# A change to a kernel

A Trainium2 kernel in raw Bass. Each change is traced through the code before it is run; then its result is given, and at the end why.

## The inputs

The reference program's inputs, by name, type and shape:

~~~text
x: float32 [16, 64, 256]
ctx_2048: float32 [16, 64, 256]
mask_BxS2_bk0: bool [16, 64]
L0_attn_Wq: float32 [256, 256]
L0_attn_Wk: float32 [256, 256]
L0_attn_Wv: float32 [256, 256]
L0_attn_Wo: float32 [256, 256]
L0_ffn_w_router: float32 [8, 256]
L0_ffn_wg: float32 [8, 640, 256]
L0_ffn_wu: float32 [8, 640, 256]
L0_ffn_wd: float32 [8, 256, 640]
L0_ffn_sg: float32 [2, 640, 256]
L0_ffn_su: float32 [2, 640, 256]
L0_ffn_sd: float32 [2, 256, 640]
L1_attn_Wq: float32 [256, 256]
L1_attn_Wk: float32 [256, 64]
L1_attn_Wv: float32 [256, 64]
L1_attn_Wo: float32 [256, 256]
L1_attn_lam: float32 [16]
L1_ffn_router_w: float32 [16, 256]
L1_ffn_expert_bias: float32 [16]
L1_ffn_gate_proj: float32 [16, 256, 224]
L1_ffn_up_proj: float32 [16, 256, 224]
L1_ffn_down_proj: float32 [16, 224, 256]
~~~

## The kernel

This version passes the check below. Parts that the changes do not touch are left out, as marked.

~~~python
from contextlib import ExitStack
import numpy as np
import concourse.bass as bass
from concourse import mybir
F32 = mybir.dt.float32
F32R = mybir.dt.float32r
BF16 = mybir.dt.bfloat16
U8 = mybir.dt.uint8
ALU = mybir.AluOpType
ACT = mybir.ActivationFunctionType
AX = mybir.AxisListType.X
P = 128
BATCH, SEQ, D = 16, 64, 256
# ... lines 14 to 16 left out
B2 = P // SEQ
HEADS, HD = 16, 16
PAIRS = HEADS // 2
CH = HEADS // C
KV = 4
JP = 2
# ... lines 23 to 29 left out
HALVES, HT = 2, TOKENS // 2
SHARED_CHUNKS = SHARED0 * I0 // P
# ... lines 32 to 37 left out
BLOCKS1 = FIXED1 + MORE1
# ... lines 39 to 59 left out
        self.eng, self.sem, self.per_round = eng, sem, per_round
    def start(self, i, n=0):
        self.base, self.n = i * self.per_round, n
    def done(self, ins):
        ins.then_inc(self.sem, 1)
        self.n += 1
    def wait(self):
        self.eng.wait_ge(self.sem, self.base + self.n)
    def end(self):
        assert self.n == self.per_round, (self.n, self.per_round)
def bc(ap, axis, n):
    ap = ap.unsqueeze(axis)
    shape = list(ap.shape)
    shape[axis] = n
    return ap.broadcast_to(shape)
def decoder_kernel(nc, x, consts, routing, w_attn0, ctx_rows, ctx_cols, ctx_lhs, blank_values, mask, w_shared0, w_routed0, w_attn1, lam, bias1, w_ffn1,
                   out, ctx_dram, blank_ctx, rows0_dram, y0_dram, rows1_dram, y1_dram):
    with ExitStack() as whole:
        X = whole.enter_context(nc.sbuf_tensor("X", [P, TILES, D], F32))
        K = whole.enter_context(nc.sbuf_tensor("K", [P, K_ALL], F32))
        KR = whole.enter_context(nc.sbuf_tensor("KR", [P, R_ALL], F32))
        ps = whole.enter_context(nc.psum_tensor("ps", [P, 8, 512], F32))
        dest0 = whole.enter_context(nc.sbuf_tensor("dest0", [P, TOP0, TILES], mybir.dt.int32))
        wk0 = whole.enter_context(nc.sbuf_tensor("wk0", [P, TOP0, TILES], F32))
        with nc.sbuf_tensor("XN", [P, TILES, D], F32) as XN, \
# ... lines 85 to 106 left out
def attention0(nc, x, consts, routing, w_attn, ctx_rows, ctx_cols, mask, X, XN, xh, xl, K, KR, ps, logits, rows_dram,
# ... lines 108 to 110 left out
    with ctx:
        def sb(name, shape, dt=F32):
            return ctx.enter_context(nc.sbuf_tensor("a_" + name, shape, dt))
        def slots(name, shape, dt=F32):
            return [sb(f"{name}{s}", shape, dt) for s in range(2)]
        def sem(name):
            semaphores.append(nc.alloc_semaphore("a_" + name))
            return semaphores[-1]
# ... lines 119 to 135 left out
        xn = slots("xn", [P, D])
        xn1 = slots("xn1", [P, D])
        xT = slots("xT", [P, C, P])
# ... lines 139 to 144 left out
        mx = slots("mx", [P, HEADS])
# ... lines 146 to 185 left out
        shifted = sem("shifted")
        exp_ready = sem("exp_ready")
# ... lines 188 to 209 left out
        ident = K[:, K_ID:K_ID + P]
# ... lines 211 to 213 left out
        def bank(s, n):
# ... lines 215 to 291 left out
        def _(dve):
# ... lines 293 to 295 left out
            def set_masks():
                nc.vector.tensor_copy(idb[:], ident)
                nc.vector.tensor_copy(causal[:], K[:, K_CAUSAL:K_CAUSAL + SEQ]).then_inc(causal_set, 1)
                dve.wait_ge(mask_loaded, 16 * (1 + B2))
# ... lines 300 to 304 left out
                dve.wait_ge(maskf_set, 1 + B2)
                nc.vector.tensor_scalar(maskneg[:], maskf[:], 1.0, -NEG, ALU.subtract, ALU.mult).then_inc(masks_set, 1)
# ... lines 307 to 334 left out
            def place_k(t, c):
# ... lines 336 to 340 left out
                nc.vector.tensor_tensor(
                    Kbd[s][:, c].rearrange("p b (h k) -> p b h k", h=CH), bc(kT[:, c], 2, CH),
                    bc(bc(K[:, K_H16:K_H16 + CH], 1, B2), 3, SEQ), ALU.mult).then_inc(k_placed, 1)
            def shift(t, c):
                if t is None:
                    return
                s, part = t % 2, slice(c * CH, (c + 1) * CH)
                dve.wait_ge(scored, t * C + c + 1)
                sc = bank(s, 1 + c).rearrange("p (h k) -> p h k", k=SEQ)
                step.done(nc.vector.tensor_reduce(mx[s][:, part], sc, AX, ALU.max))
                step.wait()
                nc.vector.tensor_tensor(e[s][:, part], sc, bc(mx[s][:, part], 2, SEQ), ALU.subtract).then_inc(shifted, 1)
            def row_sums(t, c):
# ... lines 354 to 356 left out
                dve.wait_ge(exp_ready, t * C + c + 1)
# ... lines 358 to 360 left out
            def add_attention(t):
# ... lines 362 to 364 left out
                nc.vector.tensor_tensor(X[:, t, :], bank(t % 2, 0)[:, 0:D], X[:, t, :], ALU.add).then_inc(x_added, 1)
                dve.wait_ge(x_added, t + 1)
                normalise(t, 1)
            def x_shift(t):
# ... lines 369 to 377 left out
                nc.vector.tensor_reduce(xm[s][:, 0:1], xs[s][:], AX, ALU.max, negate=True).then_inc(x_max_ready, 1)
# ... lines 379 to 394 left out
            def low_part(t):
# ... lines 396 to 398 left out
                nc.vector.tensor_tensor(xl[:, :, bass.ds(t * P, P)], xT1[t % 2][:], xh[:, :, bass.ds(t * P, P)].bitcast(F32),
                                        ALU.subtract).then_inc(low_ready, 1)
# ... lines 401 to 418 left out
        def _(act):
            act.wait_ge(half_set, 1)
            nc.scalar.activation(spare[:], half[:], ACT.Exp)
            def apply_norm(t, k):
# ... lines 423 to 426 left out
                to = (xn[s][:], xn1[s][:], XN[:, t, :])[k]
                nc.scalar.activation(to, X[:, t, :], ACT.Identity, bias=shift_by[k][s][:], scale=rstd[k][s][:]).then_inc(xn_ready[k], 1)
            def keep_xT(t, k):
                if t is None:
                    return
                s = t % 2
                act.wait_ge(xn_turned[k], t + 1)
                if k == 1 and t >= 2:
                    act.wait_ge(low_ready, t - 1)
                at = (bank(s, 0)[:, 0:D], side(s)[:, 0:D], side(s)[:, D:2 * D])[k]
                to = xT[s] if k == 0 else xT1[s]
                nc.scalar.copy(to[:], at.rearrange("p (c t) -> p c t", c=C)).then_inc(xT_ready[k], 1)
# ... lines 439 to 448 left out
            def keep_qT(t):
# ... lines 450 to 453 left out
                nc.scalar.copy(qT[s][:], bank(s, 0)[:, 0:D].rearrange("p (c t) -> p c t", c=C)).then_inc(qT_ready, 1)
            def exps(t, c):
                if t is None:
                    return
                s, part = t % 2, slice(c * CH, (c + 1) * CH)
                act.wait_ge(shifted, t * C + c + 1)
                nc.scalar.activation(e[s][:, part], e[s][:, part], ACT.Exp, scale=float(HD) ** -0.5).then_inc(exp_ready, 1)
            def keep_pT(t, h):
# ... lines 462 to 465 left out
                nc.scalar.copy(PT[s][:, 4 * h:4 * h + 4, :], bank(s, h).rearrange("p (h q) -> p h q", h=4)).then_inc(pT_ready[h], 1)
            def keep_aT(t):
# ... lines 468 to 471 left out
                nc.scalar.copy(aT[s][:], bank(s, 2)[:, 0:D].rearrange("p (c t) -> p c t", c=C)).then_inc(aT_ready, 1)
            def x_exps(t):
# ... lines 474 to 477 left out
                nc.scalar.activation(xs[s][:], xs[s][:], ACT.Exp, bias=xm[s][:, 0:1], accum_out=xm[s][:, 1:2]).then_inc(x_exp_ready, 1)
# ... lines 479 to 515 left out
        def _(pe):
            def turn_xn(t, k):
# ... lines 518 to 526 left out
                for c in range(C):
                    of = (xn[s], xn1[s], XN[:, t])[k][:, c * P:(c + 1) * P]
# ... lines 529 to 617 left out
            def x_turn_probs(t):
# ... lines 619 to 621 left out
                nc.tensor.transpose(side(t % 2)[:, D + P:2 * D], xp[t % 2][:], ident).then_inc(x_pT_turned, 1)
# ... lines 623 to 677 left out
def routed_experts(nc, tag, w_shared, w_routed, rows_dram, y_dram, X, XN, xh, xl, K, KR, ps, logits, dest, wk, raw, w_loaded,
# ... lines 679 to 681 left out
    UNITS = HALVES * SHARED_CHUNKS
    LEAD, LAG = 2, 2
    W_SLOTS, H_SLOTS = W_SLOTS0, 4
# ... lines 685 to 688 left out
    R_SLOTS, X_SLOTS = 3, 6
# ... lines 690 to 696 left out
    with ctx:
        def sb(name, shape, dt=F32):
            return ctx.enter_context(nc.sbuf_tensor(f"{tag}_{name}", shape, dt))
        def sem(name):
            semaphores.append(nc.alloc_semaphore(f"{tag}_{name}"))
            return semaphores[-1]
# ... lines 703 to 717 left out
        after = sb("after", [P, BLOCKS0, E0])
# ... lines 719 to 724 left out
        eb = sb("eb", [P, BLOCKS0], mybir.dt.int32)
# ... lines 726 to 736 left out
        xT = [sb(f"xT{n}", [P, C, P]) for n in range(2)]
# ... lines 738 to 785 left out
        ident = K[:, K_ID:K_ID + P]
# ... lines 787 to 847 left out
        def _(act):
# ... lines 849 to 866 left out
            nc.scalar.activation(scores[:], logits[:], ACT.Exp, scale=-1.0).then_inc(sig_ready, 1)
# ... lines 868 to 880 left out
            act.wait_ge(down_done, UNITS)
# ... lines 882 to 896 left out
        def _(dve):
            def split(j):
                dve.wait_ge(wh_ready, j + 1)
                nc.vector.tensor_tensor(wl[j % W_SLOTS][:], raw[j % W_SLOTS][:], wh[j % W_SLOTS][:].bitcast(F32),
                                        ALU.subtract).then_inc(wl_ready, 1)
            def low_h(u):
                dve.wait_ge(hh_ready, u + 1)
                nc.vector.tensor_tensor(hl[u % H_SLOTS][:], h[u % H_SLOTS][:], hh[u % H_SLOTS][:].bitcast(F32),
                                        ALU.subtract).then_inc(hl_ready, 1)
# ... lines 906 to 1013 left out
            def keep_x(b):
# ... lines 1015 to 1017 left out
                nc.vector.tensor_copy(xT[b % 2][:].rearrange("p c t -> p (c t)"), ps[:, 6 if b else 1, 0:D]).then_inc(x_kept, 1)
# ... lines 1019 to 1023 left out
            def low_ctx(n):
                dve.wait_ge(ctx_high, n + 1)
                part = slice(n * TILES // CTX_PARTS, (n + 1) * TILES // CTX_PARTS)
                nc.vector.tensor_tensor(craw[:, part].bitcast(F32R), craw[:, part], chigh[:, part].bitcast(F32),
                                        ALU.subtract).then_inc(ctx_low, 1)
# ... lines 1029 to 1038 left out
            dve.wait_ge(down_done, UNITS)
# ... lines 1040 to 1057 left out
        def _(pe):
# ... lines 1059 to 1062 left out
            def gate_up(u):
                j, t = u // HALVES, u % HALVES
                w = j % W_SLOTS
                tok = slice(t * HT, (t + 1) * HT)
                if t == 0:
                    pe.wait_ge(wh_ready, j + 1)
                    pe.wait_ge(wl_ready, j + 1)
                if u >= 2:
                    pe.wait_ge(h_ready, u - 1)
                for n, done in ((0, gate_ready), (1, up_ready)):
                    for c in range(C):
                        at = slice((n * C + c) * P, (n * C + c + 1) * P)
                        mm = three(ps[:, 2 * (u % 2) + n, :], wh[w][:, at], wl[w][:, at], xh[:, c, tok], xl[:, c, tok],
                                   c == 0, c == C - 1)
                    mm.then_inc(done, 1)
# ... lines 1078 to 1087 left out
            def count_rows():
# ... lines 1089 to 1092 left out
                for t in range(1, TILES):
                    nc.tensor.matmul(before[:, t * E0:NE], ones[:], chosen[:, 0:(TILES - t) * E0], start=False, stop=(t == TILES - 1),
                                     skip_group_check=True)
                for t in range(TILES):
                    mm = nc.tensor.matmul(total, ones[:], chosen[:, t * E0:(t + 1) * E0], start=(t == 0), stop=(t == TILES - 1),
                                          skip_group_check=True)
                mm.then_inc(counted, 1)
            def turn_x(b):
                pe.wait_ge(xs_loaded[b % X_SLOTS], 16 * (b // X_SLOTS + 1))
                if b == 0:
                    pe.wait_ge(h_ready, UNITS - 1)
# ... lines 1104 to 1159 left out
            pe.wait_ge(h_ready, UNITS)
# ... lines 1161 to 1168 left out
            for t in range(TILES):
# ... lines 1170 to 1173 left out
                for c in range(C):
                    part = oT[c][t // 4][:, (t % 4) * P:(t % 4 + 1) * P]
                    mm = nc.tensor.transpose(ps[:, t % 4, c * P:(c + 1) * P], part, ident)
# ... lines 1177 to 1180 left out
def attention1(nc, w_attn, ctx_lhs, blank_ctx, blank_values, lam, bias, X, K, KR, ps, ctx_dram, y_dram, y_dest, wk, rows_dram, w_ffn, rw, yg, w_loaded, eb, rb, own, xs,
# ... lines 1182 to 1184 left out
    UNITS = B2 * JP
    BLK = 2 * KV
    SC = (HD // 2) ** -0.5
    XSC = 8.0 ** -0.5
# ... lines 1189 to 1193 left out
    FIRST, RETS, OUT = 3, 5, 7
# ... lines 1195 to 1200 left out
    with ctx:
        def sb(name, shape, dt=F32):
            return ctx.enter_context(nc.sbuf_tensor("b_" + name, shape, dt))
        def slots(name, shape, dt=F32):
            return [sb(f"{name}{s}", shape, dt) for s in range(2)]
        def sem(name):
            semaphores.append(nc.alloc_semaphore("b_" + name))
# ... lines 1208 to 1213 stand in the diff
        lamt = sb("lamt", [P, JP, KV])
        biast = sb("biast", [P, E1])
        lg = slots("lg", [P, E1])
# ... lines 1217 to 1227 left out
        row = slots("row", [P, ROW1])
# ... lines 1229 to 1238 left out
        after = sb("after", [P, MORE1, E1])
# ... lines 1240 to 1247 left out
        xn = slots("xn", [P, D])
# ... lines 1249 to 1251 left out
        xT = slots("xT", [P, C, P])
        cT = sb("cT", [P, C, P])
        crossed = sb("crossed", [P, D])
        rot = slots("rot", [P, 320])
        qk = slots("qk", [P, 320])
# ... lines 1257 to 1263 stand in the diff
        d = slots("d", [P, UNITS, KV, SEQ])
        dsum = slots("dsum", [P, UNITS * KV])
        PT = slots("PT", [P, UNITS, 2, P])
# ... lines 1267 to 1301 left out
        v_placed = sem("v_placed")
        qT_turned = sem("qT_turned")
        kT_turned = sem("kT_turned")
# ... lines 1305 to 1310 stand in the diff
        diff_ready = sem("diff_ready")
        relu_ready = sem("relu_ready")
        dsum_ready = sem("dsum_ready")
# ... lines 1314 to 1347 left out
        ident = K[:, K_ID:K_ID + P]
# ... lines 1349 to 1390 left out
        def _(pool):
# ... lines 1392 to 1422 left out
            def differences(t, b):
# ... lines 1424 to 1426 left out
                pool.wait_ge(w_ready, t * B2 + b + 1)
# ... lines 1428 to 1431 left out
                nc.gpsimd.tensor_tensor(d[s][:, u].rearrange("p u g k -> p (u g) k"), e4[:, :, 0], e4[:, :, 1],
                                        ALU.subtract).then_inc(diff_ready, 1)
            def normalise_diff(t, b):
# ... lines 1435 to 1437 left out
                pool.wait_ge(relu_ready, t * B2 + b + 1)
                pool.wait_ge(dsum_ready, t * B2 + b + 1)
                db = d[s][:, u].rearrange("p u g k -> p (u g) k")
                nc.gpsimd.tensor_tensor(db, db, bc(dsum[s][:, b * JP * KV:(b + 1) * JP * KV], 2, SEQ), ALU.mult).then_inc(probs_ready, 1)
            def scatter(t):
# ... lines 1443 to 1446 left out
                for k in range(TOP1):
                    pool.indirect_dma_start(rows_dram.rearrange("b p d -> (b p) d"),
                                            bass.IndirectOffsetOnAxis(ap=dest[t % 2][:, k:k + 1], axis=0), row[t % 2][:], None
# ... lines 1450 to 1477 left out
        def _(dve):
            step = Steps(dve, dve_step, 0)
            step.start(0)
# ... lines 1481 to 1486 stand in the diff
                nc.vector.tensor_copy(sel[:, :, 0, 0:2], bc(eye, 2, 2))
                nc.vector.tensor_scalar(sel[:, :, 0, 2], eye, 0.0, None, ALU.mult)
# ... lines 1489 to 1491 left out
                for q in range(2):
                    ins = nc.vector.tensor_copy(selr[:, q].rearrange("p (h j r) -> p h j r", h=2, j=G4),
                                                ident.rearrange("p (j h q r) -> p q h j r", j=G4, h=2, q=2)[:, q])
# ... lines 1495 to 1528 left out
            def place_k(t):
                if t is None:
                    return
# ... lines 1532 to 1553 stand in the diff
                step.done(nc.vector.reciprocal(w[s][:, u], esum[s][:, u, :, 1]))
                step.wait()
                step.done(nc.vector.tensor_tensor(w[s][:, u], w[s][:, u], lamt[:], ALU.mult))
                step.wait()
                nc.vector.tensor_tensor(w[s][:, u], w[s][:, u], esum[s][:, u, :, 0], ALU.mult).then_inc(w_ready, 1)
            def diff_sums(t, b):
# ... lines 1560 to 1562 left out
                dve.wait_ge(relu_ready, t * B2 + b + 1)
                ds = dsum[s][:, b * JP * KV:(b + 1) * JP * KV]
                step.done(nc.vector.tensor_reduce(ds, d[s][:, b * JP:(b + 1) * JP].rearrange("p u g k -> p (u g) k"), AX, ALU.add))
                step.wait()
                ds3 = ds.rearrange("p (u g) -> p u g", u=JP)
                step.done(nc.vector.scalar_tensor_tensor(out=ds3, in0=esum[s][:, b * JP:(b + 1) * JP, :, 0], scalar=1e-6, in1=ds3,
# ... lines 1569 to 1578 left out
            def query_rows(t):
# ... lines 1580 to 1583 left out
                nc.vector.tensor_scalar(xq[:], X[:, t, :], mv[s][:, 0:1], rstd[s][:], ALU.subtract, ALU.mult).then_inc(xn_ready[1], 1)
            def query_low(t):
# ... lines 1586 to 1589 left out
                nc.vector.tensor_tensor(xq_lo[:], xq[:], xq_hi[:].bitcast(F32), ALU.subtract).then_inc(xq_low, 1)
            def maxima(t, k):
                if t is None:
                    return
                dve.wait_ge(s_ready, t * SU + 2 * k + 2)
                nc.vector.tensor_reduce(smax[t % 2][:, k // C, k % C, :], ps[:, FIRST:FIRST + 2, :].rearrange("p u (g n) -> p (u g) n", g=2),
                                        AX, ALU.max, negate=True).then_inc(s_max, 1)
            def add_cross(t):
# ... lines 1598 to 1602 left out
                nc.vector.tensor_tensor(crossed[:], ps[:, OUT, 0:D], rden[:], ALU.mult).then_inc(read_cross, 1)
# ... lines 1604 to 1607 left out
            def place(t):
# ... lines 1609 to 1613 left out
                with nc.allow_low_precision(reason="a sum of zeros and a single whole number"):
                    nc.vector.tensor_reduce(dest[s][:], at_slot[s][:], AX, ALU.add).then_inc(dest_ready, 1)
# ... lines 1616 to 1619 left out
            def take_logits(t):
# ... lines 1621 to 1624 left out
                nc.vector.tensor_tensor(lg[s][:], ps[:, OUT, 0:E1], biast[:], ALU.add).then_inc(logits_kept, 1)
                if 0 < t < TILES - 1:
                    dve.wait_ge(prefixed, t)
                    nc.vector.tensor_tensor(slot_at[1 - s][:], ps[:, OUT, D:D + E1], K[:, K_REG:K_REG + E1], ALU.add).then_inc(slots_read, 1)
# ... lines 1629 to 1635 left out
            def choose(t):
# ... lines 1637 to 1645 left out
                with nc.allow_low_precision(reason="a sum of zeros and at most a single one"):
                    nc.vector.tensor_reduce(chosen[:, t * E1:(t + 1) * E1], hit[s][:], AX, ALU.add).then_inc(chosen_ready, 1)
                step.wait()
                step.done(nc.vector.tensor_scalar(send[:, t, 0, :], lexp[s][:], lsum[s][:], None, ALU.mult))
            def pick(t):
# ... lines 1651 to 1657 left out
                nc.vector.tensor_reduce(row[s][:, D:ROW1], spread[s][:].rearrange("p a e k -> p (a e) k"), AX, ALU.add).then_inc(row_ready, 1)
            def assign_blocks():
# ... lines 1660 to 1683 left out
                b_steps.done(nc.vector.tensor_reduce(rbf[:], past[:], AX, ALU.add))
                b_steps.wait()
                nc.vector.tensor_copy(eb[:], ebf[:])
# ... lines 1687 to 1689 left out
                nc.vector.tensor_tensor(own[:, FIXED1:BLOCKS1], bc(ebf[:], 2, E1), bc(iota, 1, MORE1), ALU.is_equal)
                b_steps.end()
            for n in SPAN:
# ... lines 1693 to 1708 left out
                maxima(b_, 3)
                add_cross(c_)
                add_attention(a_)
                maxima(b_, 4)
                rope(front(e_))
                query_rows(a_)
                maxima(b_, 5)
                take_logits(c_)
                query_low(a_)
                place_k(front(e_))
                if e_ == 0:
                    add_rows(1)
# ... lines 1721 to 1735 stand in the diff
                maxima(a_, 1)
                diff_sums(e_, 0)
                maxima(a_, 2)
# ... lines 1739 to 1742 left out
        def _(act):
            def apply_norm(t, k):
# ... lines 1745 to 1750 left out
                to = row[t % 2][:, 0:D] if k == 2 else xn[t % 2][:]
                nc.scalar.activation(to, X[:, t, :], ACT.Identity, bias=shift_by[n][:], scale=rstd[n][:]).then_inc(xn_ready[k], 1)
            def keep_xT(t, k):
# ... lines 1754 to 1760 stand in the diff
                    return
                act.wait_ge(v_ready, t + 1)
                if t == 0:
                    act.wait_ge(vbd_cleared, 1)
                for h in range(2):
                    at = slice(h * SEQ, (h + 1) * SEQ)
                    src = ps[at, 2, 0:B2 * 2 * HD].rearrange("p (b g d) -> p b g d", b=B2, g=2)
                    ins = nc.scalar.copy(Vbd[t % 2][at, :, :, h * HD:(h + 1) * HD], src)
                ins.then_inc(v_placed, 1)
            def keep_qT(t):
                if t is None:
# ... lines 1772 to 1783 stand in the diff
                act.wait_ge(diff_ready, t * B2 + b + 1)
                db = d[t % 2][:, b * JP:(b + 1) * JP].rearrange("p u g k -> p (u g k)")
                nc.scalar.activation(db, db, ACT.Relu).then_inc(relu_ready, 1)
# ... lines 1787 to 1815 left out
            def keep_q(t):
# ... lines 1817 to 1819 left out
                nc.scalar.copy(Q[t % 2][0:QROWS].rearrange("p b m -> p (b m)"),
                               ps[0:QROWS, FIRST:FIRST + 2, :].rearrange("p u n -> p (u n)")).then_inc(q_ready, 1)
# ... lines 1822 to 1826 left out
            def x_exp(t, g):
# ... lines 1828 to 1832 left out
                nc.scalar.activation(PX[g % RING][:].rearrange("p c m -> p (c m)"), ps[:, RETS + G_TURN[g] % 2, :], ACT.Exp,
                                     scale=XSC).then_inc(turn_read, 1)
            def keep_ret(t):
# ... lines 1836 to 1838 left out
                nc.scalar.copy(ret[:], ps[:, OUT, :].rearrange("p (k m) -> p k m", k=2)).then_inc(ret_ready, 1)
            def exp_logits(t):
# ... lines 1841 to 1844 left out
                nc.scalar.activation(lexp[s][:], best[s][:, 0:TOP1], ACT.Exp, bias=lmax[s][:], accum_out=lsum[s][:]).then_inc(l_exp, 1)
            for n in SPAN:
# ... lines 1847 to 1852 left out
                keep_xT(front(e_), 0)
                apply_norm(c_, 2)
                place_v(front(e_))
                keep_xT(c_, 2)
                query_high(a_)
                x_exp(b_, 4)
# ... lines 1859 to 1877 stand in the diff
                x_exp(b_, 11)
                x_exp(b_, 12)
# ... lines 1880 to 1892 left out
        def _(pe):
            def turn_xn(t, k):
# ... lines 1895 to 1907 stand in the diff
            def project(t):
                if t is None:
# ... lines 1910 to 1915 stand in the diff
                    mm = nc.tensor.matmul(ps[:, 1, 0:320], xT[s][:, c, :], W[:, c, W_QK:W_QK + 320],
# ... lines 1917 to 1923 stand in the diff
                    for h in range(2):
                        rows = slice(h * SEQ, (h + 1) * SEQ)
                        for c in range(C):
                            wv = W[:, c, W_V:W_V + KV * HD].rearrange("p (n h d) -> p n h d", h=2, d=HD)[:, :, h, :]
                            dst = ps[rows, 2, b * 2 * HD:(b + 1) * 2 * HD].rearrange("p (n d) -> p n d", d=HD)
                            mm = nc.tensor.matmul(dst, xT[s][:, c, b * SEQ:(b + 1) * SEQ], wv, start=(c == 0), stop=(c == C - 1))
                mm.then_inc(v_ready, 1)
            def turn_qk(t):
                if t is None:
                    return
# ... lines 1934 to 1940 stand in the diff
                        mm = nc.tensor.matmul(ps[rows, 0, n * SEQ:(n + 1) * SEQ], qk[s][rows, n * SEQ:(n + 1) * SEQ], ident[rows, rows],
                                              start=True, stop=True, tile_position=(b * SEQ, b * SEQ))
                mm.then_inc(qT_turned, 1)
                for b in range(B2):
                    rows = slice(b * SEQ, (b + 1) * SEQ)
                    mm = nc.tensor.matmul(ps[rows, 1, 0:SEQ], qk[s][rows, D:D + SEQ], ident[rows, rows],
                                          start=True, stop=True, tile_position=(b * SEQ, b * SEQ))
                mm.then_inc(kT_turned, 1)
            def score(t, j):
# ... lines 1950 to 1952 left out
                if j == 0:
# ... lines 1954 to 1956 left out
                        pe.wait_ge(x_added, 1)
                    pe.wait_ge(qT_ready, t + 1)
# ... lines 1959 to 1965 stand in the diff
                                     start=True, stop=False)
                for b in range(B2):
                    rows = slice(b * SEQ, (b + 1) * SEQ)
                    bank = ps[:, (j * B2 + b) % 3, :]
# ... lines 1970 to 1975 stand in the diff
                pe.wait_ge(probs_ready, t * B2 + b + 1)
                if t == 0:
                    pe.wait_ge(qT_ready if b else k_placed, 2)
                for n in range(4):
                    part = d[t % 2][:, b * JP + n // 2, 2 * (n % 2):2 * (n % 2) + 2].rearrange("p g k -> p (g k)")
                    mm = nc.tensor.transpose(ps[:, 1 - b, n * P:(n + 1) * P], part, ident)
                mm.then_inc(pT_turned[b], 1)
            def weigh_values(t):
# ... lines 1984 to 1986 left out
                for b in range(B2):
# ... lines 1988 to 1990 left out
                    for n in range(4):
                        j, g, r = n // 2, n % 2, 32 * n
                        dst = ps[r:r + 32, 2, 0:D].rearrange("p (h b q) -> p b h q", h=2, b=B2)[:, b]
                        mm = nc.tensor.matmul(dst, Vbd[s][:, b, g, :], PT[s][:, b * JP + j, g, :].rearrange("p (h q) -> p h q", h=2),
# ... lines 1995 to 2041 left out
            def second_scores(t, g):
                if t is None:
                    return
                s = t % 2
                pe.wait_ge(turn_read, t * TURNS + (M_TURN[g // G4] + 1 if g % G4 == 0 else G_TURN[g] - 1))
                if g == 0 and t > 0:
                    pe.wait_ge(turn_read, t * TURNS + G_TURN[0] - 1)
                for c in range(C):
                    mm = nc.tensor.matmul(ps[:, RETS + G_TURN[g] % 2, c * D:(c + 1) * D], Cx[s][0:KROWS, g // G4, g % G4, c * P:(c + 1) * P],
                                          Q[s][0:KROWS, g // G4, :], start=True, stop=True)
                mm.then_inc(turn_filled, 1)
# ... lines 2053 to 2072 left out
            def spread_ret(t):
# ... lines 2074 to 2078 left out
                for q in range(2):
                    for k in range(2):
                        mm = nc.tensor.matmul(ps[64 * k:64 * k + 64, OUT, q * D:(q + 1) * D], selr[:, q], ret[:, k],
# ... lines 2082 to 2090 left out
            def route(t):
# ... lines 2092 to 2094 left out
                if 0 < t < TILES - 1:
                    count_in_front(t - 1, ps[:, OUT, D:D + E1])
                for c in range(C):
                    mm = nc.tensor.matmul(ps[:, OUT, 0:E1], cT[:, c, :], W[:, c, W_R:W_R + E1],
                                          start=(c == 0), stop=(c == C - 1))
                mm.then_inc(logits_ready, 1)
            def keep_busy(n, bank=RETS):
                for _ in range(n):
                    nc.tensor.matmul(ps[:, bank, :].rearrange("p (h k) -> p h k", k=SEQ), idb[:], bc(causal[:], 1, BLK),
# ... lines 2104 to 2109 left out
            for n in SPAN:
                e_, a_, b_, c_ = tiles(n)
                if a_ == 0:
                    keep_busy(3)
                turn_max(c_, 2)
                score(a_, 0)
# ... lines 2116 to 2138 stand in the diff
                weigh_ctx(c_, 1)
                if c_ == TILES - 1:
                    count_in_front(TILES - 2, ps[:, 0, 0:E1])
                turn_max(c_, 3)
                if c_ == TILES - 1:
                    keep_busy(4, FIRST)
# ... lines 2145 to 2148 left out
                second_scores(c_, 11)
                if c_ == TILES - 1:
                    keep_busy(3, FIRST)
                second_scores(c_, 12)
                second_scores(c_, 13)
# ... lines 2154 to 2157 left out
                second_scores(c_, 14)
                second_scores(c_, 15)
# ... lines 2160 to 2165 left out
                second_scores(b_, 0)
                first_scores(b_, 6)
                first_scores(b_, 7)
                if c_ == TILES - 1:
                    keep_busy(3, FIRST)
                spread_ret(c_)
                if c_ == TILES - 1:
                    keep_busy(8, FIRST)
                    pe.wait_ge(read_cross, TILES)
                    keep_busy(10, FIRST)
# ... lines 2176 to 2213 left out
def sparse_experts(nc, tag, w_dram, rows_dram, y_dram, X, K, KR, ps, rw, w_loaded, eb, rb, own, xs_first, x_loaded, out):
    ctx = ExitStack()
    semaphores = list(w_loaded) + list(x_loaded)
    FIRST, W_SLOTS, X_SLOTS, Y_SLOTS, A_SLOTS = W_SLOTS1 + LATE1, 12, 14, 8, 8
# ... lines 2218 to 2220 left out
    with ctx:
        def sb(name, shape, dt=F32):
            return ctx.enter_context(nc.sbuf_tensor(f"{tag}_{name}", shape, dt))
        def sem(name):
            semaphores.append(nc.alloc_semaphore(f"{tag}_{name}"))
            return semaphores[-1]
        rw = rw + [sb(f"rw{n}", [P, W1])[:] for n in range(FIRST, W_SLOTS)]
        w_loaded = w_loaded + [sem(f"w_loaded{n}") for n in range(FIRST, W_SLOTS)]
# ... lines 2229 to 2238 left out
        to = [sb(f"to{n}", [P, 1], mybir.dt.int32) for n in range(A_SLOTS)]
# ... lines 2240 to 2268 left out
        ident = K[:, K_ID:K_ID + P]
# ... lines 2270 to 2272 left out
        def _(sp):
# ... lines 2274 to 2301 left out
            for n in range(Y_SLOTS):
                sp.wait_ge(y_sent[n], 16 * ((BLOCKS1 + Y_SLOTS - 1 - n) // Y_SLOTS))
# ... lines 2304 to 2311 left out
        def _(pool):
# ... lines 2313 to 2315 left out
            for b in range(BLOCKS1):
                pool.wait_ge(to_ready, b + 1)
                pool.wait_ge(y_kept, b + 1)
                pool.indirect_dma_start(y_dram, bass.IndirectOffsetOnAxis(ap=to[b % A_SLOTS][:, 0:1], axis=0), ys[b % Y_SLOTS][:], None
                                        ).then_inc(y_sent[b % Y_SLOTS], 16)
        @block.scalar
        def _(act):
# ... lines 2323 to 2332 left out
            def high_x(b):
                act.wait_ge(x_turned, b + 1)
                if b >= 2:
                    act.wait_ge(scored, b - 1)
                nc.scalar.copy(xh[b % 2][:].rearrange("p c t -> p (c t)"), ps[:, 6, 0:D]).then_inc(xh_ready, 1)
            def keep_y(b):
# ... lines 2339 to 2342 left out
                nc.scalar.activation(ys[b % Y_SLOTS][:], down_bank(b), ACT.Copy, scale=pick[b % A_SLOTS][:, 0:1]).then_inc(y_kept, 1)
            high_w(0)
            high_x(0)
# ... lines 2346 to 2357 stand in the diff
                    high_w(b + H_SLOTS)
                if b >= 2:
                    keep_y(b - 2)
            keep_hT(BLOCKS1 - 1)
            for b in range(BLOCKS1 - 2, BLOCKS1):
                keep_y(b)
        @block.vector
        def _(dve):
            def low_x(b):
                dve.wait_ge(xh_ready, b + 1)
                nc.vector.tensor_tensor(xl[b % 2][:].rearrange("p c t -> p (c t)"), ps[:, 6, 0:D],
                                        xh[b % 2][:].rearrange("p c t -> p (c t)").bitcast(F32), ALU.subtract).then_inc(x_kept, 1)
            def low_w(b):
                dve.wait_ge(wh_ready, b + 1)
                nc.vector.tensor_tensor(wl[b % 2][:], rw[b % W_SLOTS][:, 0:DN], wh[b % H_SLOTS][:].bitcast(F32),
                                        ALU.subtract).then_inc(wl_ready, 1)
            def pick_own(b):
# ... lines 2375 to 2380 left out
                nc.vector.tensor_reduce(pick[b % A_SLOTS][:], aux[b % 2][:], AX, ALU.add).then_inc(picked, 1)
            def address(b):
# ... lines 2383 to 2385 left out
                nc.vector.tensor_tensor(to[b % A_SLOTS][:], pick[b % A_SLOTS][:, 1:2], nowhere[:, b:b + 1], ALU.min).then_inc(to_ready, 1)
            nc.vector.tensor_scalar(nowhere[:], KR[:, R_BLK:R_BLK + BLOCKS1], float(P), K[:, K_PAD:K_PAD + 1], ALU.mult,
                                    ALU.add).then_inc(nowhere_set, 1)
            dve.wait_ge(nowhere_set, 1)
            dve.wait_ge(h_set, 1)
            low_w(0)
# ... lines 2392 to 2403 stand in the diff
                address(b)
            for t in range(TILES):
# ... lines 2406 to 2413 left out
        def _(pe):
            def turn_x(b):
# ... lines 2416 to 2418 left out
                for c in range(C):
                    mm = nc.tensor.transpose(ps[:, 6, c * P:(c + 1) * P], xs[b % X_SLOTS][:, c * P:(c + 1) * P], ident)
                mm.then_inc(x_turned, 1)
            def gate_up(b):
                pe.wait_ge(wl_ready, b + 1)
                pe.wait_ge(x_kept, b + 1)
                if b >= 4:
                    pe.wait_ge(h_ready, b - 3)
                for c in range(C):
                    at = slice(c * GU, (c + 1) * GU)
                    nc.tensor.matmul(ps[:, b % 4, 0:GU], xh[b % 2][:, c, :], wh[b % H_SLOTS][:, at], start=(c == 0), stop=False)
                    nc.tensor.matmul(ps[:, b % 4, 0:GU], xh[b % 2][:, c, :], wl[b % 2][:, at], start=False, stop=False)
                    mm = nc.tensor.matmul(ps[:, b % 4, 0:GU], xl[b % 2][:, c, :], wh[b % H_SLOTS][:, at], start=False, stop=(c == C - 1))
                mm.then_inc(scored, 1)
            def turn_h(b):
# ... lines 2434 to 2436 left out
                for c in range(2):
                    mm = nc.tensor.transpose(ps[:, 4 + b % 2, c * P:(c + 1) * P], h[b % 2][:, c * P:(c + 1) * P], ident)
                mm.then_inc(h_turned, 1)
            def down(b):
                pe.wait_ge(h_kept, b + 1)
                if 1 <= b < BLOCKS1 - 2:
# ... lines 2443 to 2447 left out
            def keep_busy(n):
                for _ in range(n):
                    nc.tensor.transpose(ps[:, 6, 0:P], ident, ident)
# ... lines 2451 to 2459 stand in the diff
                    down(b - 2)
            turn_h(BLOCKS1 - 1)
            for b in range(BLOCKS1 - 2, BLOCKS1):
                down(b)
            keep_busy(24)
            pe.wait_ge(y_kept, BLOCKS1)
            for n in range(Y_SLOTS):
                pe.wait_ge(y_sent[n], 16 * ((BLOCKS1 + Y_SLOTS - 1 - n) // Y_SLOTS))
            keep_busy(30)
            for t in range(TILES):
                pe.wait_ge(yk_loaded[t], 16)
                for k in range(2):
                    mm = nc.tensor.matmul(ps[:, t, 0:D], ident, yk[t][:, k], start=(k == 0), stop=(k == 1))
# ... lines 2473 to 2570 left out
~~~

## The check

Each version is built for the chip and then run in the instruction-level simulator with its race detector on. The run must end, and the outputs must be finite and agree with the reference within bounds. A version can fail by a data race, a semaphore race, a deadlock, NaN or inf, wrong values, a read of memory that it has not written, or a refusal by the build. The simulator fills memory that was never written with NaN and refuses most reads of bytes that still belong to an earlier tile.

## Change 1, to the kernel above

~~~diff
--- before.py
+++ after.py
@@ -1208,6 +1208,7 @@
             return semaphores[-1]
         W = sb("W", [P, C, W_ALL])
         idb = sb("idb", [P, P], BF16)
+        idr = sb("idr", [P, P], F32R)
         sel = sb("sel", [P, SB, 2, 3, 32], F32R)
         causal = sb("causal", [P, SEQ], BF16)
         half = sb("half", [P, 1])
@@ -1257,7 +1258,7 @@
         qT = slots("qT", [P, JP, 2, SEQ])
         Kbd = slots("Kbd", [P, BLK, SEQ])
         Vbd = slots("Vbd", [P, B2, 2, 2 * HD])
-        mx = slots("mx", [P, UNITS * BLK])
+        mx = slots("mx", [P, UNITS, BLK], F32R)
         e = slots("e", [P, UNITS, KV, 2, SEQ])
         esum = slots("esum", [P, UNITS, KV, 2])
         w = slots("w", [P, UNITS, KV])
@@ -1305,6 +1306,7 @@
         qT_ready = sem("qT_ready")
         k_placed = sem("k_placed")
         scored = sem("scored")
+        max_ready = sem("max_ready")
         shifted = sem("shifted")
         exp_ready = sem("exp_ready")
         w_ready = sem("w_ready")
@@ -1481,6 +1483,7 @@
             b_steps = Steps(dve, block_step, B_STEPS)
             def set_masks():
                 nc.vector.tensor_copy(idb[:], ident)
+                nc.vector.tensor_copy(idr[:], ident)
                 nc.vector.tensor_copy(causal[:], K[:, K_CAUSAL:K_CAUSAL + SEQ]).then_inc(mask_set, 1)
             def set_selectors():
                 eye = ident.rearrange("p (b r) -> p b r", b=SB)
@@ -1532,22 +1535,17 @@
                 dve.wait_ge(kT_turned, t + 1)
                 nc.vector.tensor_tensor(Kbd[t % 2][:], bc(ps[:, 1, 0:SEQ], 1, BLK), bc(K[:, K_B8:K_B8 + BLK], 2, SEQ),
                                         ALU.mult).then_inc(k_placed, 1)
-            def shift(t, k):
-                if t is None:
-                    return
-                s, u = t % 2, k % B2 * JP + k // B2
+            def greatest(t, k):
+                if t is None:
+                    return
                 dve.wait_ge(scored, t * UNITS + k + 1)
-                sc = ps[:, k % 3, :].rearrange("p (h k) -> p h k", k=SEQ)
-                m = mx[s][:, u * BLK:(u + 1) * BLK]
-                step.done(nc.vector.tensor_reduce(m, sc, AX, ALU.max))
-                step.wait()
-                eu = e[s][:, u].rearrange("p g h k -> p (g h) k")
-                nc.vector.tensor_tensor(eu, sc, bc(m, 2, SEQ), ALU.subtract).then_inc(shifted, 1)
+                nc.vector.tensor_reduce(mx[t % 2][:, k, :], ps[:, k % 3, :].rearrange("p (h k) -> p h k", k=SEQ), AX, ALU.max,
+                                        negate=True).then_inc(max_ready, 1)
             def weights(t, b):
                 if t is None:
                     return
                 s, u = t % 2, slice(b * JP, (b + 1) * JP)
-                dve.wait_ge(exp_ready, t * B2 + b + 1)
+                dve.wait_ge(exp_ready, t * UNITS + B2 + b + 1)
                 step.done(nc.vector.tensor_reduce(esum[s][:, u].rearrange("p u g h -> p (u g h)"),
                                                   e[s][:, u].rearrange("p u g h k -> p (u g h) k"), AX, ALU.add))
                 step.wait()
@@ -1721,15 +1719,15 @@
                     take(1)
                 maxima(b_, 6)
                 choose(c_)
-                shift(e_, 0)
-                shift(e_, 1)
+                greatest(e_, 0)
+                greatest(e_, 1)
                 maxima(b_, 7)
-                shift(e_, 2)
-                shift(e_, 3)
+                greatest(e_, 2)
+                greatest(e_, 3)
                 if e_ == 0:
                     rope(1)
+                maxima(a_, 0)
                 weights(e_, 0)
-                maxima(a_, 0)
                 weights(e_, 1)
                 if e_ == 0:
                     place_k(1)
@@ -1754,7 +1752,7 @@
                 if t is None:
                     return
                 act.wait_ge(xn_turned[k], t + 1)
-                to, bank = (xT[t % 2], int(t == 1)) if k == 0 else (cT, OUT)
+                to, bank = (xT[t % 2], FIRST * int(t == 1)) if k == 0 else (cT, OUT)
                 nc.scalar.copy(to[:], ps[:, bank, 0:D].rearrange("p (c t) -> p c t", c=C)).then_inc(xT_ready[k], 1)
             def place_v(t):
                 if t is None:
@@ -1772,12 +1770,13 @@
                     return
                 act.wait_ge(qT_turned, t + 1)
                 nc.scalar.copy(qT[t % 2][:].rearrange("p j h q -> p (j h q)"), ps[:, 0, 0:D]).then_inc(qT_ready, 1)
-            def exps(t, b):
-                if t is None:
-                    return
-                act.wait_ge(shifted, t * UNITS + b + 3)
-                eb = e[t % 2][:, b * JP:(b + 1) * JP].rearrange("p u g h k -> p (u g h k)")
-                nc.scalar.activation(eb, eb, ACT.Exp, scale=SC).then_inc(exp_ready, 1)
+            def exps(t, k):
+                if t is None:
+                    return
+                act.wait_ge(shifted, t * UNITS + k + 1)
+                u = k % B2 * JP + k // B2
+                nc.scalar.activation(e[t % 2][:, u].rearrange("p g h k -> p (g h k)"), ps[:, k % 3, :], ACT.Exp, scale=SC
+                                     ).then_inc(exp_ready, 1)
             def relu(t, b):
                 if t is None:
                     return
@@ -1859,19 +1858,22 @@
                 keep_qT(front(e_))
                 if e_ == 0:
                     apply_norm(1, 0)
-                    keep_xT(1, 0)
                 x_exp(b_, 5)
                 x_exp(b_, 6)
                 exp_logits(c_)
                 keep_max(b_, 2)
                 x_exp(b_, 7)
                 x_exp(b_, 8)
+                exps(e_, 0)
+                exps(e_, 1)
                 x_exp(b_, 9)
+                exps(e_, 2)
                 x_exp(b_, 10)
-                exps(e_, 0)
+                exps(e_, 3)
+                if e_ == 0:
+                    keep_xT(1, 0)
                 keep_q(a_)
                 keep_max(b_, 3)
-                exps(e_, 1)
                 if e_ == 0:
                     place_v(1)
                     keep_qT(1)
@@ -1895,13 +1897,11 @@
                 if t is None:
                     return
                 pe.wait_ge(xn_ready[k], t + 1)
-                if k == 0 and t == 1:
-                    pe.wait_ge(shifted, 2)
-                elif k == 0:
+                if k == 0 and t != 1:
                     pe.wait_ge(pT_ready[1], t)
-                else:
+                if k == 2:
                     pe.wait_ge(read_cross, t + 1)
-                of, bank = (xn[t % 2], int(t == 1)) if k == 0 else (row[t % 2], OUT)
+                of, bank = (xn[t % 2], FIRST * int(t == 1)) if k == 0 else (row[t % 2], OUT)
                 for c in range(C):
                     mm = nc.tensor.transpose(ps[:, bank, c * P:(c + 1) * P], of[:, c * P:(c + 1) * P], ident)
                 mm.then_inc(xn_turned[k], 1)
@@ -1910,6 +1910,8 @@
                     return
                 s = t % 2
                 pe.wait_ge(xT_ready[0], t + 1)
+                if t == 1:
+                    pe.wait_ge(exp_ready, 2)
                 if t > 1:
                     pe.wait_ge(x_added, t)
                 for c in range(C):
@@ -1917,7 +1919,7 @@
                                           start=(c == 0), stop=(c == C - 1))
                 mm.then_inc(qk_ready, 1)
                 if t == 1:
-                    pe.wait_ge(shifted, 3)
+                    pe.wait_ge(exp_ready, 3)
                 if t > 1:
                     pe.wait_ge(aT_ready, t)
                 for b in range(B2):
@@ -1934,7 +1936,7 @@
                 s = t % 2
                 pe.wait_ge(rope_ready, t + 1)
                 if t == 1:
-                    pe.wait_ge(shifted, UNITS)
+                    pe.wait_ge(exp_ready, UNITS)
                 for n in range(2 * JP):
                     for b in range(B2):
                         rows = slice(b * SEQ, (b + 1) * SEQ)
@@ -1959,7 +1961,7 @@
                     pe.wait_ge(k_placed, t + 1)
                 else:
                     pe.wait_ge(v_placed, t + 1)
-                    pe.wait_ge(shifted, t * UNITS + 1)
+                    pe.wait_ge(exp_ready, t * UNITS + 1)
                 for b in range(B2):
                     bank = ps[:, (j * B2 + b) % 3, :]
                     nc.tensor.matmul(bank.rearrange("p (h k) -> p h k", k=SEQ), idb[:], bc(causal[:], 1, BLK),
@@ -1970,6 +1972,12 @@
                     nc.tensor.matmul(bank, qT[s][rows, j].rearrange("p h q -> p (h q)"),
                                      Kbd[s][rows].rearrange("p h k -> p (h k)"), start=False, stop=True,
                                      tile_position=(b * SEQ, 0)).then_inc(scored, 1)
+            def shift(t, k):
+                if t is None:
+                    return
+                pe.wait_ge(max_ready, t * UNITS + k + 1)
+                nc.tensor.matmul(ps[:, k % 3, :].rearrange("p (h k) -> p h k", k=SEQ), idr[:], bc(mx[t % 2][:, k, :], 2, SEQ),
+                                 start=False, stop=True, skip_group_check=True).then_inc(shifted, 1)
             def turn_probs(t, b):
                 if t is None:
                     return
@@ -2116,23 +2124,27 @@
                 weigh_ctx(c_, 0)
                 second_scores(c_, 7)
                 second_scores(c_, 8)
+                shift(a_, 0)
                 first_scores(c_, 14)
+                shift(a_, 1)
                 first_scores(c_, 15)
                 if a_ in (0, 1):
                     keep_busy(5)
                 score(a_, 1)
+                second_scores(c_, 9)
+                shift(a_, 2)
+                second_scores(c_, 10)
+                shift(a_, 3)
                 if a_ == 0:
                     turn_xn(1, 0)
                     project(1)
                     turn_qk(1)
-                    pe.wait_ge(exp_ready, 1)
+                    pe.wait_ge(exp_ready, UNITS)
                     keep_busy(6)
                     pe.wait_ge(diff_ready, 1)
                     keep_busy(8)
                     pe.wait_ge(relu_ready, 1)
                     keep_busy(4)
-                second_scores(c_, 9)
-                second_scores(c_, 10)
                 spread_q(b_)
                 if b_ == 0:
                     keep_busy(6)
@@ -2346,12 +2358,12 @@
             high_w(1)
             high_w(2)
             for b in range(BLOCKS1):
+                if b + 1 < BLOCKS1:
+                    high_x(b + 1)
                 act.wait_ge(scored, b + 1)
                 if b >= 2:
                     act.wait_ge(h_ready, b - 1)
                 nc.scalar.activation(gate[b % 2][:], ps[:, b % 4, 0:I1], ACT.Silu).then_inc(silu, 1)
-                if b + 1 < BLOCKS1:
-                    high_x(b + 1)
                 if b >= 1:
                     keep_hT(b - 1)
                 if b + H_SLOTS < BLOCKS1:
@@ -2392,12 +2404,12 @@
             low_x(0)
             low_w(1)
             for b in range(BLOCKS1):
+                if b + 1 < BLOCKS1:
+                    low_x(b + 1)
                 dve.wait_ge(silu, b + 1)
                 if b >= 2:
                     dve.wait_ge(h_turned, b - 1)
                 nc.vector.tensor_tensor(h[b % 2][:, 0:I1], gate[b % 2][:], ps[:, b % 4, I1:GU], ALU.mult).then_inc(h_ready, 1)
-                if b + 1 < BLOCKS1:
-                    low_x(b + 1)
                 if b + 2 < BLOCKS1:
                     low_w(b + 2)
                 pick_own(b)
@@ -2451,9 +2463,9 @@
             keep_busy(1)
             turn_x(0)
             for b in range(BLOCKS1):
-                gate_up(b)
                 if b + 1 < BLOCKS1:
                     turn_x(b + 1)
+                gate_up(b)
                 if b >= 1:
                     turn_h(b - 1)
                 if b >= 2:
~~~

### Trace

1. The hunks in order.
 - `idr` [P,P] F32R is added; `mx` becomes [P, UNITS, BLK] F32R; `max_ready` is added.
 - `set_masks` also copies `ident` to `idr`.
 - DVE `shift` becomes `greatest`: a negated max of bank `k % 3` into `mx[t%2][:, k, :]`. `weights` waits for `t*UNITS + B2 + b + 1`.
 - In the DVE loop, `maxima(a_, 0)` moves before `weights(e_, 0)`.
 - `keep_xT` and `turn_xn` for t = 1 use bank FIRST = 3 instead of 1.
 - ACT `exps` now runs per unit k, from PSUM bank `k % 3` to `e`. Its four calls are interleaved with `x_exp` 9 and 10; `keep_xT(1, 0)` moves later.
 - PE waits on `shifted` become waits on `exp_ready`. A PE `shift` adds the negated maximum into the bank with start=False.
 - The PE loop is reordered.
 - In `sparse_experts`, `high_x(b+1)`, `low_x(b+1)` and `turn_x(b+1)` move to the front of trip b.

2. Arithmetic of the shift. `score` writes each whole bank with the mask matmul, start=True, then adds q·k with start=False. `shift` multiplies `idr` by `bc(mx, 2, SEQ)`, shape [128, 8, 64], 512 columns, one bank. Does it accumulate or overwrite? The Trainium skill's PSUM page says a matmul without `first_mm` adds where the bit is set, and that VectorE and ScalarE accesses do not change bits. Between `score(t,0)` and shifts 0 and 1 the PE issues context work and `second_scores` on RETS banks 5/6, and `first_scores` on banks 3/4 (`maxima` reads them there). The printed lines show no start=True in bank 0 or 1 in that span; the bank of `weigh_ctx` is left out. Between `score(t,1)` and shifts 2 and 3 only `second_scores` 9 and 10 run. So it accumulates. F32R rounds the maximum, but one shift applies to a whole 64-key row.

3. Does that rounding survive the difference? `w` is lam·esum0/esum1, so the scale of e1 cancels. The denominator adds `1e-6` times esum0, so the scale of e0 cancels too. Values hold, and exp stays near 1 at its greatest.

4. Operand legality. `idr` and `mx` are both F32R and both written by DVE as F32R. The moving operand has a step of 0 innermost; the Trainium skill does not give a rule about that. ACT reads PSUM and writes SBUF, and DVE reads one PSUM input: legal. The reduction is a max, not a sum; the `allow_low_precision` blocks printed all surround sums. A refusal cannot be derived here. Growth is 512 B per partition for `idr`, and `mx` keeps 32 elements.

5. Who writes `idr` and `mx` before PE reads? `idr` is copied in `set_masks` on DVE, long before `greatest`, and PE waits `max_ready >= 4t+k+1`, an increment on a later instruction of DVE, whose queue is strict FIFO. `mx` of slot s is rewritten at t+2 only after `scored` of t+2, which PE issues after shift(t). Matmuls complete in program order, so the reuse is ordered.

6. Bank hazards within a tile. k = 0,1,2,3 use banks 0,1,2,0. `score(t,1)` waits `exp_ready >= 4t+1`, so exps 0 has left bank 0 before k = 3 overwrites it. Each `shift` follows its reduction by `max_ready`, and each `exps` follows its matmul by `shifted >= 4t+k+1`. For t = 0: shifted 1..4 and exp_ready 1..4; for t = 5: 21..24. One increment per unit, so counts agree.

7. Units: u = `k % B2 * JP + k // B2` gives 0, 2, 1, 3. `weights(t,0)` reads u 0 and 1, that is k 0 and 2, and waits 4t+3. `weights(t,1)` reads u 2 and 3, k 1 and 3, and waits 4t+4. Both sufficient.

8. `e` is now written by ACT. Are tile t−2's readers finished? Pool `differences` increments `diff_ready`, and ACT's own `relu(t-2, b)` waits for it. Pool itself waited `w_ready`, which follows DVE's reads of `e`. Ordered without DVE writing.

9. Later bank reuse. `turn_probs` b = 0 writes bank 1 after probs_ready, hence after exp_ready 4t+3, which covers exps 1; b = 1 writes bank 0 after exp_ready 4t+4. For the next tile, bank 0 is covered by ACT's `qT_ready`, and bank 1 by the k path. Tile 1's `project` waits exp_ready 2 for bank 1 and 3 for bank 2, and `turn_qk` waits 4 for bank 0. Each matches its last reader.

10. `turn_xn(1,0)` into bank 3 has only `xn_ready`. Is bank 3 busy? At a_ = 0, b_ and c_ are empty, so `first_scores` and `spread_q` do nothing. `keep_busy` defaults to bank 5 there, and FIRST is passed only from the last c_ on. `project(1)` waits `xT_ready` before any later PE use of bank 3.

11. Deadlock, steady tile. PE: score 0, second 7, 8, shift 0, first 14, shift 1, first 15, score 1, second 9, shift 2, second 10, shift 3. ACT: x_exp 7, 8, exps 0, 1, x_exp 9, exps 2, x_exp 10, exps 3. DVE: greatest 0, 1, maxima 7, greatest 2, 3. Score 1 needs exps 0, which needs x_exp 8 and shift 0, both fed earlier on PE. Greatest 2 needs maxima 7, fed by first 15, before score 1. Second 10 needs the turn two back, x_exp 8. No edge points backward. The ring wait of `x_exp` is left out, but second 10 already depended on x_exp 8 before `weigh_ctx(c_, 1)`.

12. Trip a_ = 0: ACT runs exps 3 then `keep_xT(1,0)`; PE runs shift 3 then `turn_xn(1,0)` and `project(1)`. DVE `rope(1)` comes after greatest 3. PE's `exp_ready >= 4` is met by exps 3. PE's wait on `relu_ready` needs `weights(0,0)`, ACT `place_v(1)` and `keep_qT(1)`, all fed by `turn_qk(1)` already issued. It runs through.

13. `maxima(a_, 0)` before `weights(e_, 0)`: it needs `first_scores`, which needs `keep_q(a_)`, after exps 3 and before any use of w. `turn_probs` already needed `diff_sums(e_, 0)`, placed after maxima 0 and 1. No new cycle.

14. Experts. PE trip b: `turn_x(b+1)`, then `gate_up(b)`. Bank 6 still holds block b until `low_x(b)` increments `x_kept` to b+1. Formerly `gate_up(b)`'s `pe.wait_ge(x_kept, b + 1)` came first; now only a wait inside `turn_x` can order it. Its three lines of waits are left out, so nothing printed decides this. A guard such as x_kept ≥ b for block b would be satisfiable: `low_x(b-1)` is issued at the front of trip b−2, after `high_x(b-1)` needing scored b−2, from PE trip b−3.

15. The remaining expert hazards: `high_x(b+1)` overwrites `xh[(b+1)%2]` after `scored >= b`, that is gate_up(b−1). `low_x(b+1)` follows through `xh_ready`, so `xl` is safe too. The last trip skips the calls by `b + 1 < BLOCKS1`. `silu(b)` needs gate_up(b), which needs x_kept b+1 from the previous trip: no cycle.

16. Weighing: the attention rewrite closes on counts, banks and order. Its riskiest access, unit 3 over unit 0 in bank 0, is closed by `pe.wait_ge(exp_ready, t * UNITS + 1)`. The open points are the unseen waits in `turn_x`, which would give a race on bank 6 if absent, and the builder's view of the F32R broadcast. No printed line shows a fault, so the forecast is a pass.

Verdict before the run: it passes the check (chance of passing: 72 in 100).

### Result

The version passed the check. It also gave the right result on a Trainium2 chip.

## Why change 1 passed

A near version deadlocked:

~~~text
DeadlockException: Deadlock detected!
simulate(): machine quiescent with 54 timeline(s) still parked — deadlock:
  core 0 I-5034: parked on SemWait { wait: SyncWait { sync_type: semaphore, id: 178, ant_name: Some("b_vt_ready"), wait_mode: sem_ge_imm, wait_value: Some(1), wait_reg: None }, receive_overhead_ns: 0 }
  core 0 I-5197: parked on SemWait { wait: SyncWait { sync_type: semaphore, id: 151, ant_name: Some("b_rope_parts"), wait_mode: sem_ge_imm, wait_value: Some(2), wait_reg: None }, receive_overhead_ns: 35 }
[cut]
~~~

From that version to this one:

~~~diff
--- before.py
+++ after.py
@@ -1859,5 +1859,4 @@
                 if e_ == 0:
                     apply_norm(1, 0)
-                    keep_xT(1, 0)
                 x_exp(b_, 5)
                 x_exp(b_, 6)
@@ -1872,4 +1871,6 @@
                 x_exp(b_, 10)
                 exps(e_, 3)
+                if e_ == 0:
+                    keep_xT(1, 0)
                 keep_q(a_)
                 keep_max(b_, 3)
~~~

The rule comes from the code. ACT, DVE and PE each issue in program order, so an ACT wait must not stand ahead of the ACT work that lets PE reach its producer.

At tile 0, PE issues `score(a_, 1)` before `turn_xn(1, 0)`. The former holds `pe.wait_ge(exp_ready, t * UNITS + 1)`, met by ACT's `exps(e_, 0)`. ACT's `keep_xT(1, 0)` holds `act.wait_ge(xn_turned[k], t + 1)`, that is 2, raised only by `turn_xn(1, 0)`.

Here `keep_xT(1, 0)` follows `exps(e_, 3)`. All four exponentials are therefore issued first, PE passes `score(a_, 1)` and the shifts, and tile 1 is then turned.

The near version put `keep_xT(1, 0)` right after `apply_norm(1, 0)`. ACT then waits for `turn_xn(1, 0)`, while PE waits in `score(0, 1)` for `exps(0, 0)`, queued behind ACT's wait: a cycle. The printed message names neither of those waits. It shows `b_rope_parts` parked for 2, which fits tile 1 never being projected. That wait and `b_vt_ready` are likely downstream, but their producers are left out, so the printed lines do not show it.

Counts and banks also close. `weights` waits for 4t+3 and 4t+4, matching units k 0,2 and 1,3, and `project(1)` waits 2 and 3 for banks 1 and 2.

The trace in hindsight. Step 12 decided it: it sets `keep_xT(1,0)` after exps 3 and `turn_xn(1,0)` after shift 3. It did not show the cycle that the earlier position would make.

One phrase in step 12 is false: "all fed by `turn_qk(1)`". `place_v(1)` waits for `v_ready`, raised by `project(1)`, and `weights(0,0)` waits for `exp_ready`, raised by ACT; only `keep_qT(1)` of the three waits on `turn_qk(1)`. The conclusion stands, since those producers are issued earlier.

Step 2 left the bank of `weigh_ctx` open, step 11 relied on the unprinted `G_TURN`, and step 14 on the unseen waits in `turn_x`. The pass settles, for the checker, the bank 6 race and the F32R broadcast doubt; the chip run gave the right result too.

To carry over. When a change makes a PE step wait on new ACT work, check every earlier ACT instruction in the same trip, prologue ones for the next tile included, for a wait on something PE issues after that step.
